# A change to a kernel

A Trainium2 kernel in raw Bass. Each change is traced through the code before it is run; then its result is given, and at the end why.

## The inputs

From the reference program:

~~~python
kernel_name = 'mk_xattn_ffn_d1_seqx_r8_0f091e'
~~~

The reference program's inputs, by name, type and shape:

~~~text
x: float32 [2, 512, 128]
ctx_1024: float32 [2, 77, 128]
mask_Bx1xSxS2_ik1: int32 [2, 1, 512, 77]
L0_xattn_Wv: float32 [8, 8]
L0_xattn_Wk: float32 [8, 8]
L0_xattn_Wq: float32 [8, 8]
L0_xattn_Wo: float32 [128, 128]
L0_xattn_bo: float32 [128]
L0_ffn_router_w: float32 [8, 128]
L0_ffn_w_fc: float32 [8, 512, 128]
L0_ffn_w_proj: float32 [8, 128, 512]
L0_ffn_shared_fc: float32 [512, 128]
L0_ffn_shared_proj: float32 [128, 512]
~~~

## The kernel

This version passes the check below. Parts that the changes do not touch are left out, as marked.

~~~python
from contextlib import ExitStack
import concourse.bass as bass
from concourse import mybir
F32 = mybir.dt.float32
F32R = mybir.dt.float32r
BF16 = mybir.dt.bfloat16
I32 = mybir.dt.int32
ALU = mybir.AluOpType
ACT = mybir.ActivationFunctionType
AX_X = mybir.AxisListType.X
P = 128
B, S, D = 2, 512, 128
NT = B * S // P
TB = S // P
H, HD = 16, 8
SK = 77
SKP = 80
UH = H // 2
JH = 4
NU = NT * 2
UPB = TB * 2
CH = UH * SKP // P
NE = 8
NN = NE + 1
FF = 512
# ... lines 26 to 32 stand in the diff
SMALL = 3 * HD
def xattn_moe(nc, x, ctx_t, mask, small, wo_r, bo, w_all, out):
    ctx = ExitStack()
    with ctx:
        def sb(name, shape, dt):
            return ctx.enter_context(nc.sbuf_tensor(name, shape, dt))
        def sem(name):
            return ctx.enter_context(nc.semaphore(name))
# ... lines 41 to 44 left out
        small_sb = sb("small_sb", [P, SMALL], F32)
        wo_sb = sb("wo_sb", [P, D + NE], F32)
        bo_sb = sb("bo_sb", [P, D], F32)
        ident = sb("ident", [P, P], F32)
        ident_bf = sb("ident_bf", [P, P], BF16)
        head_mask = sb("head_mask", [P, H], F32)
        group_mask = sb("group_mask", [P, JH], F32)
        minus_half = sb("minus_half", [P, TB], F32)
# ... lines 53 to 55 left out
        mv = sb("mv", [P, 2, NT, 2], F32)
        var_eps = sb("var_eps", [P, 2, NT], F32)
        rstd = sb("rstd", [P, 2, NT], F32)
        xn = sb("xn", [P, NT, D], F32)
        xn_hi = sb("xn_hi", [P, B, S], F32R)
        xn_lo = sb("xn_lo", [P, B, S], F32R)
        bd = sb("bd", [P, 3, H, HD], F32)
# ... lines 63 to 67 left out
        vblk_t = sb("vblk_t", [P, B, H, SKP], F32)
        vblk = sb("vblk", [P, B * 2 * CH, P], F32)
        mask_bias = sb("mask_bias", [P, NT, SK], BF16)
        s_max = sb("s_max", [P, 2, UH], F32)
        s_sum = sb("s_sum", [P, 2, UH], F32)
# ... lines 73 to 79 stand in the diff
        x2 = sb("x2", [P, NT, D], F32)
        xn2 = sb("xn2", [P, NT, D], F32)
        xn2_t = sb("xn2_t", [P, B, S], F32)
        x2_hi = sb("x2_hi", [P, B, S], F32R)
        x2_lo = sb("x2_lo", [P, B, S], F32R)
# ... lines 85 to 90 left out
        comb = sb("comb", [P, B, TB, NE], F32)
        root = sb("root", [P, B, TB, NE], F32)
        root_t = sb("root_t", [TB * NE, B, P], F32)
        w_raw = sb("w_raw", [P, 2, 2 * FF], F32)
        w_hi = sb("w_hi", [P, 2, 2 * FF], F32R)
        w_lo = sb("w_lo", [P, 2, 2 * FF], F32R)
        root_b = sb("root_b", [P, 2, B, S], F32)
        xs = sb("xs", [P, B, S], F32)
# ... lines 99 to 105 stand in the diff
        y_out = sb("y_out", [P, NT, D], F32)
        ps = ctx.enter_context(nc.psum_tensor("ps", [P, 8, 512], F32))
# ... lines 108 to 113 stand in the diff
        w_in = [sem("w_in0"), sem("w_in1")]
        root_in = [[sem(f"root_in{q}{h}") for h in range(B)] for q in range(2)]
# ... lines 116 to 123 stand in the diff
        kv_done, kv_read, kq_done, kblk_ready = (sem(n) for n in (
            "kv_done", "kv_read", "kq_done", "kblk_ready"))
        vt_done, vblk_ready = sem("vt_done"), sem("vblk_ready")
        score_done, max_done, sub_done, exp_done, sum_done, rec_done, norm_done = (sem(n) for n in (
            "score_done", "max_done", "sub_done", "exp_done", "sum_done", "rec_done", "norm_done"))
        pt_done, pt_read, pv_half, attn_read, proj_o = (sem(n) for n in (
            "pt_done", "pt_read", "pv_half", "attn_read", "proj_o"))
        x2_done, xt2_done, xn2_read, x2_hi_done, x2_lo_done = (sem(n) for n in (
            "x2_done", "xt2_done", "xn2_read", "x2_hi_done", "x2_lo_done"))
        logit_done, logit_read, rexp_done, comb_done, root_done, root_t_done, root_t_read = (
            sem(n) for n in ("logit_done", "logit_read", "rexp_done", "comb_done", "root_done",
                             "root_t_done", "root_t_read"))
        w_hi_done, w_lo_done = sem("w_hi_done"), sem("w_lo_done")
        xs_done, xs_hi_done, xs_lo_done = sem("xs_done"), sem("xs_hi_done"), sem("xs_lo_done")
        up_done, relu_done, square_done, hid_hi_done, hid_lo_done, down_done = (sem(n) for n in (
            "up_done", "relu_done", "square_done", "hid_hi_done", "hid_lo_done", "down_done"))
        y_read, y_t_done, y_ready = sem("y_read"), sem("y_t_done"), sem("y_ready")
        def at_least(eng, s, n):
            if not isinstance(n, int) or n > 0:
                eng.wait_ge(s, n)
        def heads_of(bank):
            return ps[:, bank, 0:JH * SK].rearrange("p (j k) -> p j k", k=SK)
        def slot_of(n):
            return (n + 1) % 2
        block = ctx.enter_context(nc.Block())
        @block.sync
        def _(sp):
# ... lines 151 to 153 left out
            sp.dma_start(x_sb[:, TB:NT, :], x_v[:, TB:NT, :]).then_inc(x_in[1], 16)
            sp.dma_start(wo_sb[:, :], wo_r).then_inc(wo_in, 16)
            sp.dma_start(bo_sb[:, :], bo.partition_broadcast(P)).then_inc(bo_in, 16)
            for n in range(2):
                sp.dma_start(w_raw[:, slot_of(n), :], w_all[n, :, :]).then_inc(w_in[slot_of(n)], 16)
            def load_w(n, slot):
                at_least(sp, w_lo_done, n - 1)
                sp.dma_start(w_raw[:, slot, :], w_all[n, :, :]).then_inc(w_in[slot], 16)
            def load_root(n, slot, h):
                at_least(sp, xs_done, 2 * (n - 1) + h - 3)
                sp.dma_start(root_b[:, slot, h, :],
                             root_dram[n - 1, h * S:(h + 1) * S].partition_broadcast(P))\
                  .then_inc(root_in[slot][h], 16)
            load_w(2, 1)
            for h in range(B):
                sp.wait_ge(root_t_read, h + 1)
                sp.dma_start(root_dram.rearrange("e (b t p) -> b t e p", b=B, t=TB)[h, :, :, :],
                             root_t[:, h, :]).then_inc(root_out[h], 16)
# ... lines 172 to 185 left out
        def _(pool):
            steps = [0]
            def link(ins):
# ... lines 189 to 215 stand in the diff
            root_inverse(1, 0, 1)
            for i in range(NE):
                last = pool.memset(prio[:, i:i + 1], float(NE - i))
            last.then_inc(const_ready, 1)
            pool.memset(vblk_t[:, :, :, SK:SKP], 0.0).then_inc(const_ready, 1)
# ... lines 221 to 228 stand in the diff
                pool.wait_ge(kv_read, 2)
                pool.tensor_tensor(vblk_t[:, b, :, 0:SK], v_t[:, b, :].unsqueeze(1).broadcast_to([P, H, SK]),
                                   head_mask[:, :].unsqueeze(2).broadcast_to([P, H, SK]),
                                   ALU.mult).then_inc(vblk_t_ready, 1)
            def split_lo(n, slot):
                pool.wait_ge(w_hi_done, n + 1)
                pool.tensor_tensor(w_lo[:, slot, :], w_raw[:, slot, :], w_hi[:, slot, :].bitcast(F32),
                                   ALU.subtract).then_inc(w_lo_done, 1)
            for k in range(NU):
# ... lines 238 to 240 left out
                if k == 4:
                    pool.wait_ge(bo_in, 16)
                    pool.wait_ge(x_in[0], 16)
                    pool.wait_ge(x_in[1], 16)
                    pool.tensor_tensor(x_bo[:, :, :], x_sb[:, :, :],
                                       bo_sb[:, :].unsqueeze(1).broadcast_to([P, NT, D]), ALU.add)\
# ... lines 247 to 253 stand in the diff
            pool.tensor_tensor(root[:, 0, :, :].rearrange("p t e -> p (t e)"),
                               comb[:, 0, :, :].rearrange("p t e -> p (t e)"),
                               plus_half[:, :], ALU.pow).then_inc(root_done, 1)
            root_inverse(3, 1, 1)
            def scale_x(n, slot, turn, h):
                m = 2 * (n - 1) + h
                pool.wait_ge(root_in[slot][h], 16 * turn)
# ... lines 261 to 275 stand in the diff
                          bass.AP(tensor=small.tensor, offset=0, ap=[[0, H], [SMALL, HD], [1, SMALL]]))\
                .then_inc(small_in, 16)
            act.dma_start(ctx_sb[:, :], ctx_t).then_inc(ctx_in, 16)
            act.wait_ge(kv_done, 1)
# ... lines 280 to 289 stand in the diff
                act.activation(prob[:, k % 2, :, :], s_sub[:, k % 2, :, :], ACT.Exp, scale=SCALE)\
                    .then_inc(exp_done, 1)
            def read_transposed(k):
                b, half, qt = k // UPB, k % UPB // TB, k % TB
                if b > 0:
                    act.wait_ge(pv_half, half + 1)
                at = 0
                for i, cnt in enumerate((3, CH - 3)):
                    act.wait_ge(pt_done, 2 * k + i + 1)
                    act.activation(prob_t[:, half, at:at + cnt, qt * P:(qt + 1) * P],
                                   ps[:, PROB_BANK[i], 0:cnt * P].rearrange("p (c q) -> p c q", q=P),
                                   ACT.Copy).then_inc(pt_read, 1)
                    at += cnt
            def read_attn(b):
                act.wait_ge(pv_half, 2 * b + 2)
                if b > 0:
# ... lines 306 to 312 stand in the diff
                act.activation(w_hi[:, slot, :], w_raw[:, slot, :], ACT.Copy).then_inc(w_hi_done, 1)
# ... lines 314 to 339 stand in the diff
                at_least(act, square_done, i - 1)
                act.activation(hid_r[:, f % 2, :], ps[:, f, :], ACT.Relu).then_inc(relu_done, 1)
# ... lines 342 to 371 stand in the diff
        @block.vector
        def _(dve):
            steps = [0]
            def link(ins):
                steps[0] += 1
                ins.then_inc(dve_step, 1)
                dve.wait_ge(dve_step, steps[0])
            def layer_norm_stats(which, src, g):
                for t in range(g * TB, (g + 1) * TB):
                    last = dve.bn_stats(stats[:, which, t, :], src[:, t, :])
                link(last)
                for t in range(g * TB, (g + 1) * TB):
                    last = dve.bn_aggr(mv[:, which, t, :], stats[:, which, t, :])
                link(last)
                dve.tensor_scalar(var_eps[:, which, g * TB:(g + 1) * TB], mv[:, which, g * TB:(g + 1) * TB, 1],
                                  EPS, None, ALU.add).then_inc(var_ready, 1)
# ... lines 388 to 403 stand in the diff
            dve.wait_ge(kq_done, 1)
            link(dve.tensor_tensor(
                kblk[:, :, :, :],
                ps[:, PROB_BANK[1], 0:B * SK].rearrange("p (b k) -> p b k", k=SK).unsqueeze(2)
                .broadcast_to([P, B, JH, SK]),
                group_mask[:, :].unsqueeze(1).unsqueeze(3).broadcast_to([P, B, JH, SK]), ALU.mult))
# ... lines 410 to 416 stand in the diff
                                  ps[:, 2 * (k % 2):2 * (k % 2) + 2, 0:JH * SK]
                                  .rearrange("p g (j k) -> p g j k", k=SK), AX_X, ALU.max)\
                    .then_inc(max_done, 1)
            def scores_sub(k):
                dve.wait_ge(max_done, k + 1)
                at_least(dve, exp_done, k - 1)
                dve.tensor_tensor(s_sub[:, k % 2, :, :].rearrange("p (g j) k -> p g j k", j=JH),
# ... lines 424 to 426 left out
                                  .broadcast_to([P, 2, JH, SK]), ALU.subtract).then_inc(sub_done, 1)
            def probs_sum(k):
                dve.wait_ge(exp_done, k + 1)
                dve.tensor_reduce(s_sum[:, k % 2, :], prob[:, k % 2, :, :], AX_X, ALU.add).then_inc(sum_done, 1)
# ... lines 431 to 434 left out
            def residual(b):
                dve.wait_ge(proj_o, b + 1)
                dve.wait_ge(xbo_ready, 1)
                dve.tensor_tensor(x2[:, b * TB:(b + 1) * TB, :],
                                  ps[:, MISC_BANK, :].rearrange("p (t d) -> p t d", d=D),
                                  x_bo[:, b * TB:(b + 1) * TB, :], ALU.add).then_inc(x2_done, 1)
                dve.wait_ge(x2_done, b + 1)
            def split_x2(b):
                dve.wait_ge(xn2_read, b + 1)
                dve.tensor_copy(x2_hi[:, b, :], xn2_t[:, b, :]).then_inc(x2_hi_done, 1)
                dve.wait_ge(x2_hi_done, b + 1)
                dve.tensor_tensor(x2_lo[:, b, :], xn2_t[:, b, :], x2_hi[:, b, :].bitcast(F32), ALU.subtract)\
                    .then_inc(x2_lo_done, 1)
            for k in range(NU + 1):
# ... lines 449 to 456 left out
                if k == 0:
                    dve.wait_ge(x_in[1], 16)
                    layer_norm_stats(0, x_sb, 1)
# ... lines 460 to 475 stand in the diff
                    .then_inc(logit_read, 1)
            def over_experts(a):
                return a.unsqueeze(2).broadcast_to([P, TB, NE])
            def router_top2(b):
# ... lines 480 to 493 left out
                link(dve.tensor_reduce(r_s[:, 5, :], r_a[:, :, :], AX_X, ALU.max))
                link(dve.tensor_tensor(r_a[:, :, :], r_a[:, :, :], over_experts(r_s[:, 5, :]), ALU.is_equal))
                link(dve.tensor_tensor(r_s[:, 6, :], r_s[:, 2, :], r_s[:, 4, :], ALU.add))
                link(dve.tensor_scalar(r_s[:, 6, :], r_s[:, 6, :], 1e-9, None, ALU.max))
                link(dve.reciprocal(r_s[:, 7, :], r_s[:, 6, :]))
# ... lines 499 to 514 stand in the diff
                dve.wait_ge(xs_done, m + 1)
                if not isinstance(n, int) or n > 1:
                    dve.wait_ge(up_done, FT * (2 * n + h - 1))
                dve.tensor_copy(xs_hi[:, h, :], xs[:, h, :]).then_inc(xs_hi_done, 1)
                dve.wait_ge(xs_hi_done, m + 1)
                dve.tensor_tensor(xs_lo[:, h, :], xs[:, h, :], xs_hi[:, h, :].bitcast(F32), ALU.subtract)\
                    .then_inc(xs_lo_done, 1)
            def split_w(n, slot, wturn):
# ... lines 523 to 551 stand in the diff
                                  ps[:, (PV_BANK, MISC_BANK)[h], :].rearrange("p (t d) -> p t d", d=D),
                                  x2[:, h * TB:(h + 1) * TB, :], ALU.add).then_inc(y_ready, 1)
        @block.tensor
        def _(pe):
# ... lines 556 to 559 left out
            pe.wait_ge(bd_ready, 3)
            pe.wait_ge(ctx_in, 16)
            def bd_of(i):
                return bd[:, i, :, :].rearrange("p h e -> p (h e)")
            pe.matmul(ps[:, PROB_BANK[0], 0:B * SK], lhsT=bd_of(0), rhs=ctx_sb[:, :], start=True, stop=True)
            pe.matmul(ps[:, PROB_BANK[0], 256:256 + B * SK], lhsT=bd_of(2), rhs=ctx_sb[:, :],
                      start=True, stop=True).then_inc(kv_done, 1)
            pe.wait_ge(kv_read, 1)
# ... lines 568 to 585 stand in the diff
                    r0, r1 = 32 * g, 32 * g + 32
                    dst = heads_of(2 * (k % 2) + i)
                    q = slice(qt * P, (qt + 1) * P)
                    pe.matmul(dst, lhsT=ident_bf[:, :],
                              rhs=mask_bias[:, b * TB + qt, :].unsqueeze(1).broadcast_to([P, JH, SK]),
                              start=True, stop=False)
                    last = three(dst, xn_hi[r0:r1, b, q], xn_lo[r0:r1, b, q],
                                 kblk_hi[r0:r1, b, :, :], kblk_lo[r0:r1, b, :, :], False, True)
                last.then_inc(score_done, 1)
            def transpose_probs(k):
# ... lines 596 to 602 stand in the diff
                                       rows[:, c * P:(c + 1) * P], ident[:, :])
                    if c in (2, CH - 1):
                        ins.then_inc(pt_done, 1)
            def pv(b, c):
                half = c // CH
                if c % CH == 0:
                    pe.wait_ge(pt_read, 2 * (UPB * b + TB * (half + 1)))
                    pe.wait_ge(vblk_ready, 5)
                    if b > 0 and c == 0:
                        pe.wait_ge(attn_read, b)
                ins = pe.matmul(ps[:, PV_BANK, :], lhsT=vblk[:, b * 2 * CH + c, :],
                                rhs=prob_t[:, half, c % CH, :], start=(c == 0), stop=(c == 2 * CH - 1))
                if c % CH == CH - 1:
                    ins.then_inc(pv_half, 1)
            def project_out(b):
                pe.wait_ge(attn_read, b + 1)
                if b == 0:
# ... lines 620 to 633 stand in the diff
                    transpose_x(1, xn, 1, PV_BANK, xt_done)
# ... lines 635 to 641 stand in the diff
                    at_least(pe, vblk_ready, r)
                    pe.wait_ge(const_ready, 2)
                    flat = vblk_t[:, :, :, :].rearrange("p b h k -> p (b h k)")
                    for j in range(4):
                        c = 4 * r + j
# ... lines 647 to 672 stand in the diff
                pe.wait_ge(root_done, b + 1)
                if b == 0:
                    pe.wait_ge(xn2_read, 2)
                else:
                    pe.wait_ge(root_t_read, b)
                pe.transpose(ps[0:TB * NE, MISC_BANK, 0:P], root[:, b, :, :].rearrange("p t e -> p (t e)"),
                             ident[:, :]).then_inc(root_t_done, 1)
# ... lines 680 to 685 stand in the diff
                if f == 0:
                    if first:
                        pe.wait_ge(x2_lo_done, h + 1)
                    else:
                        pe.wait_ge(xs_lo_done, 2 * (n - 1) + h + 1)
                hi, lo = (x2_hi, x2_lo) if first else (xs_hi, xs_lo)
                w = slice(f * P, (f + 1) * P)
                three(ps[:, f, :], w_hi[:, slot, w], w_lo[:, slot, w], hi[:, h, :], lo[:, h, :], True, True)\
# ... lines 694 to 730 stand in the diff
                bank = (PV_BANK, MISC_BANK)[h]
                for t in range(TB):
                    last = pe.transpose(ps[:, bank, t * P:(t + 1) * P], y_t[:, h, t * P:(t + 1) * P], ident[:, :])
                last.then_inc(y_t_done, 1)
def kernel(x, ctx_1024, mask_Bx1xSxS2_ik1, L0_xattn_Wv, L0_xattn_Wk, L0_xattn_Wq, L0_xattn_Wo, L0_xattn_bo,
# ... lines 736 to 739 left out
    up = np.concatenate([np.asarray(L0_ffn_shared_fc)[None], np.asarray(L0_ffn_w_fc)]).transpose(0, 2, 1)
    down = np.concatenate([np.asarray(L0_ffn_shared_proj)[None], np.asarray(L0_ffn_w_proj)])
    down = down.reshape(NN, D, FT, P).transpose(0, 3, 2, 1).reshape(NN, P, FF)
# ... lines 743 to 761 left out
~~~

## The check

Each version is built for the chip and then run in the instruction-level simulator with its race detector on. The run must end, and the outputs must be finite and agree with the reference within bounds. A version can fail by a data race, a semaphore race, a deadlock, NaN or inf, wrong values, a read of memory that it has not written, or a refusal by the build. The simulator fills memory that was never written with NaN and refuses most reads of bytes that still belong to an earlier tile. The race detector takes semaphore waits and drains, with what follows from them, as order. Queue order serves between TensorE's matmuls and transposes, except in the row-tile case below; on another engine it does not order a compute instruction's write after an earlier compute instruction's read, whatever the distance. It also counts as data races, when nothing orders them, two engines on one PSUM bank and 32-partition quadrant, reads included; two matmuls from different row tiles of one tiling mode into one bank and quadrant; and two Pool instructions in which different Q7 cores both read or both write the same 16 partitions, the cores being counted from each operand's start partition. A wait on an engine's compute instruction covers its earlier compute instructions. Most reads of SBUF or PSUM bytes last written under another tensor's name are refused, padding included.

## Change 1, to the kernel above

~~~diff
--- before.py
+++ after.py
@@ -26,7 +26,9 @@
 FT = FF // P
 BPN = B * FT
 NB = NN * BPN
-LAG = 2
+LAG = FT
+TLAG = 3
+PNR = 4
 EPS = 1e-5
 MASKED = -1e20
 SCALE = 1.0 / float(D) ** 0.5
@@ -73,7 +75,7 @@
         s_rec = sb("s_rec", [P, 2, UH], F32)
         s_sub = sb("s_sub", [P, 2, UH, SK], F32)
         prob = sb("prob", [P, 2, UH, SK], F32)
-        prob_n = sb("prob_n", [P, 2, UH, SKP], F32)
+        prob_n = sb("prob_n", [P, PNR, UH, SKP], F32)
         prob_t = sb("prob_t", [P, 2, CH, S], F32)
         attn_t = sb("attn_t", [P, S], F32)
         x_bo = sb("x_bo", [P, NT, D], F32)
@@ -99,7 +101,7 @@
         xs_hi = sb("xs_hi", [P, B, S], F32R)
         xs_lo = sb("xs_lo", [P, B, S], F32R)
         hid_r = sb("hid_r", [P, 2, S], F32)
-        hid = sb("hid", [P, 2, S], F32)
+        hid = sb("hid", [P, FT, S], F32)
         hid_hi = sb("hid_hi", [P, FT, S], F32R)
         hid_lo = sb("hid_lo", [P, FT, S], F32R)
         y_t = sb("y_t", [P, B, S], F32)
@@ -108,6 +110,7 @@
         PROB_BANK = (4, 5)
         Y_BANK = (4, 5)
         PV_BANK, MISC_BANK = 6, 7
+        X_BANK = (6, 7, 4, 5)
         x_in = [sem("x_in0"), sem("x_in1")]
         ctx_in, mask_in, small_in, wo_in, bo_in = (sem(n) for n in (
             "ctx_in", "mask_in", "small_in", "wo_in", "bo_in"))
@@ -116,8 +119,8 @@
         root_out = [sem("root_out0"), sem("root_out1")]
         out_done = sem("out_done")
         pool_step, dve_step = sem("pool_step"), sem("dve_step")
-        ident_ready, const_ready, bd_ready, group_ready = (sem(n) for n in (
-            "ident_ready", "const_ready", "bd_ready", "group_ready"))
+        ident_ready, const_ready, bd_ready, head_ready = (sem(n) for n in (
+            "ident_ready", "const_ready", "bd_ready", "head_ready"))
         bias_ready, xbo_ready, vblk_t_ready = sem("bias_ready"), sem("xbo_ready"), sem("vblk_t_ready")
         var_ready, rstd_ready, xn_ready = sem("var_ready"), sem("rstd_ready"), sem("xn_ready")
         xt_done, xn_hi_done, xn_lo_done = sem("xt_done"), sem("xn_hi_done"), sem("xn_lo_done")
@@ -189,27 +192,22 @@
                 steps[0] += 1
                 ins.then_inc(pool_step, 1)
                 pool.wait_ge(pool_step, steps[0])
-            link(pool.memset(ident[:, :], 0.0))
-            link(pool.affine_select(out=ident[:, :], in_=ident[:, :], compare_op=ALU.not_equal, fill=1.0,
-                                    base=0, pattern=[[-1, P]], channel_multiplier=1))
-            pool.tensor_copy(ident_bf[:, :], ident[:, :]).then_inc(ident_ready, 1)
-            link(pool.memset(minus_half[:, :], -0.5))
             link(pool.memset(head_mask[:, :], 1.0))
             link(pool.affine_select(out=head_mask[:, :], in_=head_mask[:, :], compare_op=ALU.is_ge, fill=0.0,
                                     base=0, pattern=[[-HD, H]], channel_multiplier=1))
-            link(pool.affine_select(out=head_mask[:, :], in_=head_mask[:, :], compare_op=ALU.is_ge, fill=0.0,
-                                    base=HD - 1, pattern=[[HD, H]], channel_multiplier=-1))
-            pool.wait_ge(small_in, 16)
-            for i in range(3):
-                pool.tensor_tensor(bd[:, i, :, :],
-                                   small_sb[:, i * HD:(i + 1) * HD].unsqueeze(1).broadcast_to([P, H, HD]),
-                                   head_mask[:, :].unsqueeze(2).broadcast_to([P, H, HD]),
-                                   ALU.mult).then_inc(bd_ready, 1)
+            pool.affine_select(out=head_mask[:, :], in_=head_mask[:, :], compare_op=ALU.is_ge, fill=0.0,
+                               base=HD - 1, pattern=[[HD, H]], channel_multiplier=-1).then_inc(head_ready, 1)
+            link(pool.memset(ident[:, :], 0.0))
+            pool.affine_select(out=ident[:, :], in_=ident[:, :], compare_op=ALU.not_equal, fill=1.0,
+                               base=0, pattern=[[-1, P]], channel_multiplier=1).then_inc(ident_ready, 1)
+            link(pool.memset(minus_half[:, :], -0.5))
             def root_inverse(i, which, g):
                 pool.wait_ge(var_ready, i + 1)
                 pool.tensor_tensor(rstd[:, which, g * TB:(g + 1) * TB], var_eps[:, which, g * TB:(g + 1) * TB],
                                    minus_half[:, :], ALU.pow).then_inc(rstd_ready, 1)
             root_inverse(0, 0, 0)
+            pool.wait_ge(ident_ready, 1)
+            pool.tensor_copy(ident_bf[:, :], ident[:, :]).then_inc(ident_ready, 1)
             pool.wait_ge(mask_in, 16)
             pool.tensor_scalar(mask_bias[:, :, :], mask_sb[:, :, :], 0.0, MASKED, ALU.is_equal, ALU.mult)\
                 .then_inc(bias_ready, 1)
@@ -221,8 +219,8 @@
             pool.memset(prob_n[:, :, :, SK:SKP], 0.0).then_inc(const_ready, 1)
             def normalise(k):
                 pool.wait_ge(rec_done, k + 1)
-                at_least(pool, pt_done, 2 * (k - 1))
-                pool.tensor_tensor(prob_n[:, k % 2, :, 0:SK], prob[:, k % 2, :, :],
+                at_least(pool, pt_done, 2 * (k - PNR + 1))
+                pool.tensor_tensor(prob_n[:, k % PNR, :, 0:SK], prob[:, k % 2, :, :],
                                    s_rec[:, k % 2, :].unsqueeze(2).broadcast_to([P, UH, SK]),
                                    ALU.mult).then_inc(norm_done, 1)
             def v_blocks(b):
@@ -247,7 +245,7 @@
                         .then_inc(xbo_ready, 1)
                 if k in (8, 10):
                     split_lo((k - 8) // 2, slot_of((k - 8) // 2))
-                if k == 13:
+                if k == 14:
                     root_inverse(2, 1, 0)
             pool.wait_ge(comb_done, 1)
             link(pool.memset(plus_half[:, :], 0.5))
@@ -261,15 +259,12 @@
                 at_least(pool, xs_lo_done, m - 1)
                 pool.tensor_tensor(xs[:, h, :], xn2_t[:, h, :], root_b[:, slot, h, :], ALU.mult)\
                     .then_inc(xs_done, 1)
-            def network(n, slot, turn):
-                if not isinstance(n, int) or n > 0:
-                    scale_x(n, slot, turn, 1)
-                    if not isinstance(n, int) or n < NN - 1:
-                        split_lo(n + 1, 1 - slot)
-                if not isinstance(n, int) or n < NN - 1:
-                    scale_x(n + 1, 1 - slot, turn + (1 - (1 - slot)), 0)
-            for n in range(NN):
-                network(n, slot_of(n), (n + 1) // 2)
+            scale_x(1, 0, 1, 0)
+            scale_x(1, 0, 1, 1)
+            for n in range(1, NN - 1):
+                for h in range(B):
+                    scale_x(n + 1, slot_of(n + 1), (n + 2) // 2, h)
+                split_lo(n + 1, slot_of(n + 1))
         @block.scalar
         def _(act):
             act.dma_start(small_sb[:, :],
@@ -280,10 +275,10 @@
             act.activation(k_t[:, :], ps[:, PROB_BANK[0], 0:B * SK], ACT.Copy).then_inc(kv_read, 1)
             act.activation(v_t[:, :, :].rearrange("p b k -> p (b k)"),
                            ps[:, PROB_BANK[0], 256:256 + B * SK], ACT.Copy).then_inc(kv_read, 1)
-            def xn_high(b, bank):
-                act.wait_ge(xt_done, b + 1)
-                act.activation(xn_hi[:, b, :], ps[:, bank, :], ACT.Copy).then_inc(xn_hi_done, 1)
-            xn_high(0, MISC_BANK)
+            for t in range(TB):
+                act.wait_ge(xt_done, t + 1)
+                act.activation(xn_hi[:, 0, t * P:(t + 1) * P], ps[:, X_BANK[t], 0:P], ACT.Copy)\
+                    .then_inc(xn_hi_done, 1)
             def exps(k):
                 act.wait_ge(sub_done, k + 1)
                 at_least(act, norm_done, k - 1)
@@ -306,7 +301,7 @@
                     act.wait_ge(proj_o, b)
                 act.activation(attn_t[:, :], ps[:, PV_BANK, :], ACT.Copy).then_inc(attn_read, 1)
             def read_xn2(b):
-                act.wait_ge(xt2_done, b + 1)
+                act.wait_ge(xt2_done, TB * (b + 1))
                 act.activation(xn2_t[:, b, :], ps[:, MISC_BANK, :], ACT.Copy).then_inc(xn2_read, 1)
             def split_hi(n, slot):
                 act.wait_ge(w_in[slot], 16)
@@ -314,26 +309,26 @@
             def router_exp(b):
                 act.wait_ge(logit_read, b + 1)
                 act.activation(r_exp[:, b, :, :], r_exp[:, b, :, :], ACT.Exp).then_inc(rexp_done, 1)
-            for k in range(NU + 2):
+            for k in range(NU + TLAG):
+                if k == 14:
+                    read_attn(0)
                 if k < NU:
                     exps(k)
                 if k == 3:
-                    xn_high(1, PV_BANK)
+                    act.wait_ge(xt_done, NT)
+                    act.activation(xn_hi[:, 1, :], ps[:, PV_BANK, :], ACT.Copy).then_inc(xn_hi_done, 1)
                 if 3 <= k < 8:
                     r = k - 3
                     act.wait_ge(vt_done, r + 1)
                     act.activation(vblk[:, 4 * r:4 * r + 4, :],
                                    ps[:, MISC_BANK, :].rearrange("p (c q) -> p c q", q=P), ACT.Copy)\
                         .then_inc(vblk_ready, 1)
-                if k >= 2:
-                    read_transposed(k - 2)
+                if k >= TLAG:
+                    read_transposed(k - TLAG)
                 if k in (8, 9):
                     split_hi(k - 8, slot_of(k - 8))
-                if k == 13:
-                    read_attn(0)
-            read_xn2(0)
-            read_attn(1)
-            router_exp(0)
+                if k == 17:
+                    read_xn2(0)
             def relu(n, h, f):
                 i = BPN * n + FT * h + f
                 act.wait_ge(up_done, i + 1)
@@ -342,30 +337,47 @@
             def square(n, h, f):
                 i = BPN * n + FT * h + f
                 act.wait_ge(relu_done, i + 1)
-                at_least(act, hid_lo_done, i - 1)
-                act.activation(hid[:, f % 2, :], hid_r[:, f % 2, :], ACT.Square).then_inc(square_done, 1)
-            def network(n):
+                at_least(act, hid_lo_done, i - 3)
+                act.activation(hid[:, f, :], hid_r[:, f % 2, :], ACT.Square).then_inc(square_done, 1)
+            def read_root(b):
+                act.wait_ge(root_t_done, b + 1)
+                act.activation(root_t[:, b, :], ps[0:TB * NE, MISC_BANK, 0:P], ACT.Copy).then_inc(root_t_read, 1)
+            relu(0, 0, 0)
+            router_exp(0)
+            relu(0, 0, 1)
+            square(0, 0, 0)
+            square(0, 0, 1)
+            read_attn(1)
+            relu(0, 0, 2)
+            square(0, 0, 2)
+            relu(0, 0, 3)
+            square(0, 0, 3)
+            read_xn2(1)
+            relu(0, 1, 0)
+            router_exp(1)
+            relu(0, 1, 1)
+            square(0, 1, 0)
+            read_root(0)
+            relu(0, 1, 2)
+            square(0, 1, 1)
+            relu(0, 1, 3)
+            square(0, 1, 2)
+            for n in range(1, NN):
                 for h in range(B):
                     for f in range(FT):
                         relu(n, h, f)
-                        square(n, h, f)
-                        extra(n, h, f)
-            def extra(n, h, f):
-                if (n, h, f) == (0, 0, 2):
-                    read_xn2(1)
-                if (n, h, f) == (0, 1, 0):
-                    router_exp(1)
-                if (n, h, f) == (0, 1, 1):
-                    act.wait_ge(root_t_done, 1)
-                    act.activation(root_t[:, 0, :], ps[0:TB * NE, MISC_BANK, 0:P], ACT.Copy).then_inc(root_t_read, 1)
-                if (n, h, f) == (1, 0, 1):
-                    act.wait_ge(comb_done, 2)
-                    act.activation(root[:, 1, :, :], comb[:, 1, :, :], ACT.Sqrt).then_inc(root_done, 1)
-                if (n, h, f) == (1, 0, 2):
-                    act.wait_ge(root_t_done, 2)
-                    act.activation(root_t[:, 1, :], ps[0:TB * NE, MISC_BANK, 0:P], ACT.Copy).then_inc(root_t_read, 1)
-            for n in range(NN):
-                network(n)
+                        if f > 0:
+                            square(n, h, f - 1)
+                        elif h > 0:
+                            square(n, h - 1, FT - 1)
+                        else:
+                            square(n - 1, B - 1, FT - 1)
+                        if (n, h, f) == (1, 0, 1):
+                            act.wait_ge(comb_done, 2)
+                            act.activation(root[:, 1, :, :], comb[:, 1, :, :], ACT.Sqrt).then_inc(root_done, 1)
+                        if (n, h, f) == (1, 0, 2):
+                            read_root(1)
+            square(NN - 1, B - 1, FT - 1)
             for h in range(B):
                 act.wait_ge(down_done, NB if h else NB - FT)
                 act.activation(y_t[:, h, :], ps[:, Y_BANK[h], :], ACT.Copy).then_inc(y_read, 1)
@@ -388,16 +400,17 @@
             def layer_norm_apply(i, which, src, dst, g):
                 dve.wait_ge(rstd_ready, i + 1)
                 for t in range(g * TB, (g + 1) * TB):
-                    last = dve.tensor_scalar(dst[:, t, :], src[:, t, :], mv[:, which, t, 0:1],
-                                             rstd[:, which, t:t + 1], ALU.subtract, ALU.mult)
-                last.then_inc(xn_ready, 1)
-            def xn_low(b, bank):
-                dve.wait_ge(xn_hi_done, b + 1)
-                dve.tensor_tensor(xn_lo[:, b, :], ps[:, bank, :], xn_hi[:, b, :].bitcast(F32),
-                                  ALU.subtract).then_inc(xn_lo_done, 1)
+                    dve.tensor_scalar(dst[:, t, :], src[:, t, :], mv[:, which, t, 0:1],
+                                      rstd[:, which, t:t + 1], ALU.subtract, ALU.mult).then_inc(xn_ready, 1)
+            dve.wait_ge(head_ready, 1)
+            dve.wait_ge(small_in, 16)
+            for i in range(3):
+                dve.tensor_tensor(bd[:, i, :, :],
+                                  small_sb[:, i * HD:(i + 1) * HD].unsqueeze(1).broadcast_to([P, H, HD]),
+                                  head_mask[:, :].unsqueeze(2).broadcast_to([P, H, HD]),
+                                  ALU.mult).then_inc(bd_ready, 1)
             dve.wait_ge(x_in[0], 16)
             layer_norm_stats(0, x_sb, 0)
-            dve.wait_ge(bd_ready, 1)
             link(dve.tensor_reduce(group_mask[:, :], head_mask[:, :].rearrange("p (g j) -> p j g", j=JH),
                                    AX_X, ALU.add))
             layer_norm_apply(0, 0, x_sb, xn, 0)
@@ -410,7 +423,10 @@
             link(dve.tensor_copy(kblk_hi[:, :, :, :], kblk[:, :, :, :]))
             dve.tensor_tensor(kblk_lo[:, :, :, :], kblk[:, :, :, :], kblk_hi[:, :, :, :].bitcast(F32),
                               ALU.subtract).then_inc(kblk_ready, 1)
-            xn_low(0, MISC_BANK)
+            for t in range(TB):
+                dve.wait_ge(xn_hi_done, t + 1)
+                dve.tensor_tensor(xn_lo[:, 0, t * P:(t + 1) * P], ps[:, X_BANK[t], 0:P],
+                                  xn_hi[:, 0, t * P:(t + 1) * P].bitcast(F32), ALU.subtract).then_inc(xn_lo_done, 1)
             def scores_max(k):
                 dve.wait_ge(score_done, k + 1)
                 dve.tensor_reduce(s_max[:, k % 2, :].rearrange("p (g j) -> p g j", j=JH),
@@ -460,16 +476,18 @@
                 if k == 1:
                     layer_norm_apply(1, 0, x_sb, xn, 1)
                 if k == 4:
-                    xn_low(1, PV_BANK)
-                if k == 13:
+                    dve.wait_ge(xn_hi_done, TB + 1)
+                    dve.tensor_tensor(xn_lo[:, 1, :], ps[:, PV_BANK, :], xn_hi[:, 1, :].bitcast(F32),
+                                      ALU.subtract).then_inc(xn_lo_done, 1)
+                if k == 15:
                     residual(0)
                     layer_norm_stats(1, x2, 0)
-                if k == 14:
+                if k == 16:
                     layer_norm_apply(2, 1, x2, xn2, 0)
             split_x2(0)
             def router_sub(b):
                 dve.wait_ge(logit_done, b + 1)
-                logits = ps[:, PV_BANK, 0:TB * NE].rearrange("p (t e) -> p t e", e=NE)
+                logits = ps[:, (MISC_BANK, PV_BANK)[b], 0:TB * NE].rearrange("p (t e) -> p t e", e=NE)
                 link(dve.tensor_reduce(r_s[:, 0, :], logits, AX_X, ALU.max))
                 dve.tensor_tensor(r_exp[:, b, :, :], logits,
                                   r_s[:, 0, :].unsqueeze(2).broadcast_to([P, TB, NE]), ALU.subtract)\
@@ -499,16 +517,15 @@
                 link(dve.tensor_tensor(r_a[:, :, :], r_a[:, :, :], r_b[:, :, :], ALU.add))
                 link(dve.tensor_tensor(r_c[:, :, :], r_p[:, :, :], over_experts(r_s[:, 7, :]), ALU.mult))
                 dve.tensor_tensor(comb[:, b, :, :], r_c[:, :, :], r_a[:, :, :], ALU.mult).then_inc(comb_done, 1)
-            dve.wait_ge(const_ready, 1)
-            router_sub(0)
-            router_top2(0)
-            def split_hid(n, h, f):
+            def hid_high(n, h, f):
                 i = BPN * n + FT * h + f
                 dve.wait_ge(square_done, i + 1)
                 at_least(dve, down_done, i - 3)
-                dve.tensor_copy(hid_hi[:, f, :], hid[:, f % 2, :]).then_inc(hid_hi_done, 1)
+                dve.tensor_copy(hid_hi[:, f, :], hid[:, f, :]).then_inc(hid_hi_done, 1)
+            def hid_low(n, h, f):
+                i = BPN * n + FT * h + f
                 dve.wait_ge(hid_hi_done, i + 1)
-                dve.tensor_tensor(hid_lo[:, f, :], hid[:, f % 2, :], hid_hi[:, f, :].bitcast(F32),
+                dve.tensor_tensor(hid_lo[:, f, :], hid[:, f, :], hid_hi[:, f, :].bitcast(F32),
                                   ALU.subtract).then_inc(hid_lo_done, 1)
             def split_xs(n, h):
                 m = 2 * (n - 1) + h
@@ -523,29 +540,49 @@
                 dve.wait_ge(w_in[slot], 16 * wturn)
                 dve.wait_ge(down_done, BPN * (n - 1))
                 dve.tensor_copy(w_hi[:, slot, :], w_raw[:, slot, :]).then_inc(w_hi_done, 1)
-            def network(n, slot, wturn):
+            dve.wait_ge(const_ready, 1)
+            router_sub(0)
+            router_top2(0)
+            hid_high(0, 0, 0)
+            hid_high(0, 0, 1)
+            hid_low(0, 0, 0)
+            hid_low(0, 0, 1)
+            residual(1)
+            layer_norm_stats(1, x2, 1)
+            hid_high(0, 0, 2)
+            layer_norm_apply(3, 1, x2, xn2, 1)
+            hid_low(0, 0, 2)
+            hid_high(0, 0, 3)
+            hid_low(0, 0, 3)
+            split_x2(1)
+            router_sub(1)
+            hid_high(0, 1, 0)
+            router_top2(1)
+            hid_high(0, 1, 1)
+            hid_low(0, 1, 0)
+            split_xs(1, 0)
+            hid_high(0, 1, 2)
+            hid_low(0, 1, 1)
+            hid_high(0, 1, 3)
+            hid_low(0, 1, 2)
+            for n in range(1, NN):
+                slot = slot_of(n)
                 for h in range(B):
                     for f in range(FT):
-                        split_hid(n, h, f)
-                        if (n, h, f) == (0, 0, 0):
-                            residual(1)
-                            layer_norm_stats(1, x2, 1)
-                        if (n, h, f) == (0, 0, 1):
-                            layer_norm_apply(3, 1, x2, xn2, 1)
-                        if (n, h, f) == (0, 0, 2):
-                            split_x2(1)
-                        if (n, h, f) == (0, 0, 3):
-                            router_sub(1)
-                        if (n, h, f) == (0, 1, 0):
-                            router_top2(1)
-                        if h == 0 and f == 2 and n > 0:
+                        hid_high(n, h, f)
+                        if f > 0:
+                            hid_low(n, h, f - 1)
+                        elif h > 0:
+                            hid_low(n, h - 1, FT - 1)
+                        else:
+                            hid_low(n - 1, B - 1, FT - 1)
+                        if h == 0 and f == 1:
                             split_xs(n, 1)
-                        if h == 0 and f == 3 and 0 < n < NN - 1:
-                            split_w(n + 1, 1 - slot, wturn)
-                        if h == 1 and f == 2 and n < NN - 1:
+                        if h == 0 and f == 3 and n < NN - 1:
+                            split_w(n + 1, 1 - slot, (n + 1) // 2 + 1)
+                        if h == 1 and f == 1 and n < NN - 1:
                             split_xs(n + 1, 0)
-            for n in range(NN):
-                network(n, slot_of(n), (n + 1) // 2 + 1)
+            hid_low(NN - 1, B - 1, FT - 1)
             for h in range(B):
                 dve.wait_ge(y_t_done, h + 1)
                 dve.tensor_tensor(y_out[:, h * TB:(h + 1) * TB, :],
@@ -568,18 +605,28 @@
             pe.matmul(ps[:, PROB_BANK[1], 0:B * SK], lhsT=bd_of(1), rhs=k_t[:, :],
                       start=True, stop=True).then_inc(kq_done, 1)
             def transpose_x(i, src, g, bank, done):
-                pe.wait_ge(xn_ready, i + 1)
                 for t in range(TB):
-                    last = pe.transpose(ps[:, bank, t * P:(t + 1) * P], src[:, g * TB + t, :], ident[:, :])
-                last.then_inc(done, 1)
+                    pe.wait_ge(xn_ready, TB * i + t + 1)
+                    pe.transpose(ps[:, bank, t * P:(t + 1) * P], src[:, g * TB + t, :], ident[:, :])\
+                        .then_inc(done, 1)
             pe.wait_ge(ident_ready, 1)
-            transpose_x(0, xn, 0, MISC_BANK, xt_done)
+            for t in range(TB):
+                pe.wait_ge(xn_ready, t + 1)
+                if X_BANK[t] == PROB_BANK[0]:
+                    pe.wait_ge(kv_read, 2)
+                if X_BANK[t] == PROB_BANK[1]:
+                    pe.wait_ge(kblk_ready, 1)
+                pe.transpose(ps[:, X_BANK[t], 0:P], xn[:, t, :], ident[:, :]).then_inc(xt_done, 1)
+            pe.wait_ge(ident_ready, 2)
             pe.wait_ge(bias_ready, 1)
             def scores(k):
                 b, half, qt = k // UPB, k % UPB // TB, k % TB
-                if k % UPB == 0:
-                    pe.wait_ge(xn_lo_done, b + 1)
+                if k < TB:
+                    pe.wait_ge(xn_lo_done, k + 1)
+                if k == 0:
                     pe.wait_ge(kblk_ready, 1)
+                if k == UPB:
+                    pe.wait_ge(xn_lo_done, TB + 1)
                 at_least(pe, sub_done, k - 1)
                 for i in range(2):
                     g = 2 * half + i
@@ -596,7 +643,7 @@
                 pe.wait_ge(norm_done, k + 1)
                 pe.wait_ge(const_ready, 3)
                 at_least(pe, pt_read, 2 * k)
-                rows = prob_n[:, k % 2, :, :].rearrange("p h k -> p (h k)")
+                rows = prob_n[:, k % PNR, :, :].rearrange("p h k -> p (h k)")
                 for c in range(CH):
                     i, at = (0, c) if c < 3 else (1, c - 3)
                     ins = pe.transpose(ps[:, PROB_BANK[i], at * P:(at + 1) * P],
@@ -620,14 +667,14 @@
                     pe.wait_ge(wo_in, 16)
                     pe.wait_ge(vblk_ready, 5)
                 else:
-                    pe.wait_ge(xn2_read, b)
+                    pe.wait_ge(logit_read, b)
                 for t in range(TB):
                     last = pe.matmul(ps[:, MISC_BANK, t * P:(t + 1) * P], lhsT=attn_t[:, t * P:(t + 1) * P],
                                      rhs=wo_sb[:, 0:D], start=True, stop=True)
                 last.then_inc(proj_o, 1)
             pv_at = {7: (0, (0, 1)), 8: (0, (2, 3)), 9: (0, (4,)), 11: (0, (5, 6)), 12: (0, (7, 8)), 13: (0, (9,)),
                      15: (1, (0, 1)), 16: (1, (2, 3)), 17: (1, (4,))}
-            for k in range(NU + 2):
+            for k in range(NU + TLAG):
                 if k < NU:
                     scores(k)
                 if k == 3:
@@ -635,7 +682,7 @@
                 if 3 <= k < 8:
                     r = k - 3
                     if r == 0:
-                        pe.wait_ge(xn_lo_done, 1)
+                        pe.wait_ge(xn_lo_done, TB)
                         pe.wait_ge(vblk_t_ready, 1)
                     if r == 2:
                         pe.wait_ge(vblk_t_ready, 2)
@@ -647,26 +694,25 @@
                         last = pe.transpose(ps[:, MISC_BANK, j * P:(j + 1) * P], flat[:, c * P:(c + 1) * P],
                                             ident[:, :])
                     last.then_inc(vt_done, 1)
-                if k >= 2:
-                    transpose_probs(k - 2)
+                if k >= TLAG:
+                    transpose_probs(k - TLAG)
                 if k in pv_at:
                     b, chunks = pv_at[k]
                     if k == 7:
-                        pe.wait_ge(xn_lo_done, 2)
+                        pe.wait_ge(xn_lo_done, TB + 1)
                     for c in chunks:
                         pv(b, c)
-                if k == 14:
+                if k == 15:
                     project_out(0)
-            pe.wait_ge(x2_done, 1)
-            transpose_x(2, xn2, 0, MISC_BANK, xt2_done)
-            for c in range(CH, 2 * CH):
-                pv(1, c)
+                if k == 17:
+                    pe.wait_ge(x2_done, 1)
+                    transpose_x(2, xn2, 0, MISC_BANK, xt2_done)
             def logits(b):
                 pe.wait_ge(xn2_read, b + 1)
-                if b == 0:
+                if b == 1:
                     pe.wait_ge(attn_read, 2)
                 for t in range(TB):
-                    last = pe.matmul(ps[:, PV_BANK, t * NE:(t + 1) * NE], lhsT=xn2_t[:, b, t * P:(t + 1) * P],
+                    last = pe.matmul(ps[:, (MISC_BANK, PV_BANK)[b], t * NE:(t + 1) * NE], lhsT=xn2_t[:, b, t * P:(t + 1) * P],
                                      rhs=wo_sb[:, D:D + NE], start=True, stop=True)
                 last.then_inc(logit_done, 1)
             def transpose_root(b):
@@ -680,6 +726,8 @@
             def up(n, slot, h, f):
                 i = BPN * n + FT * h + f
                 first = isinstance(n, int) and n == 0
+                if isinstance(i, int) and i < FT:
+                    pe.wait_ge(sub_done, NU - 1 + f // 2)
                 at_least(pe, relu_done, i - 3)
                 if h == 0 and f == 0:
                     pe.wait_ge(w_lo_done, n + 1)
@@ -694,37 +742,45 @@
                     .then_inc(up_done, 1)
             def down(n, slot, h, f):
                 i = BPN * n + FT * h + f
+                if isinstance(i, int) and i == 0:
+                    pe.wait_ge(pt_read, 2 * NU)
                 pe.wait_ge(hid_lo_done, i + 1)
                 w = slice(FF + f * P, FF + (f + 1) * P)
                 three(ps[:, Y_BANK[h], :], w_hi[:, slot, w], w_lo[:, slot, w], hid_hi[:, f, :], hid_lo[:, f, :],
                       isinstance(n, int) and n == 0 and f == 0, isinstance(n, int) and n == NN - 1 and f == FT - 1)\
                     .then_inc(down_done, 1)
-            def network(n, slot):
-                for j in range(BPN):
-                    up(n, slot, j // FT, j % FT)
-                    if j >= LAG:
-                        down(n, slot, (j - LAG) // FT, (j - LAG) % FT)
-                    elif not isinstance(n, int) or n > 0:
-                        down(n - 1, 1 - slot, 1, j + FT - LAG)
-                    extra(n, j)
-            def extra(n, j):
-                if (n, j) == (0, 0):
-                    project_out(1)
-                if (n, j) == (0, 2):
-                    pe.wait_ge(x2_done, 2)
-                    transpose_x(3, xn2, 1, MISC_BANK, xt2_done)
-                if (n, j) == (0, 3):
-                    logits(1)
-                if (n, j) == (0, 5):
-                    transpose_root(0)
-                if (n, j) == (1, 1):
-                    transpose_root(1)
             logits(0)
-            pe.wait_ge(sub_done, NU)
-            pe.wait_ge(pt_read, 2 * NU)
-            for n in range(NN):
-                network(n, slot_of(n))
-            for f in range(FT - LAG, FT):
+            up(0, 1, 0, 0)
+            up(0, 1, 0, 1)
+            for c in range(CH, 2 * CH):
+                pv(1, c)
+            up(0, 1, 0, 2)
+            project_out(1)
+            up(0, 1, 0, 3)
+            down(0, 1, 0, 0)
+            down(0, 1, 0, 1)
+            pe.wait_ge(x2_done, 2)
+            transpose_x(3, xn2, 1, MISC_BANK, xt2_done)
+            down(0, 1, 0, 2)
+            logits(1)
+            down(0, 1, 0, 3)
+            up(0, 1, 1, 0)
+            up(0, 1, 1, 1)
+            transpose_root(0)
+            up(0, 1, 1, 2)
+            up(0, 1, 1, 3)
+            for n in range(1, NN):
+                slot = slot_of(n)
+                for h in range(B):
+                    for f in range(FT):
+                        up(n, slot, h, f)
+                        if h > 0:
+                            down(n, slot, h - 1, f)
+                        else:
+                            down(n - 1, 1 - slot, B - 1, f)
+                        if (n, h, f) == (1, 0, 1):
+                            transpose_root(1)
+            for f in range(FT):
                 down(NN - 1, slot_of(NN - 1), 1, f)
             for h in range(B):
                 pe.wait_ge(y_read, h + 1)
~~~

### Trace

1. Hunks in order.
 - Constants: LAG=4, TLAG=3, PNR=4.
 - `prob_n` goes from 2 to 4 slots, `hid` from 2 to FT=4.
 - X_BANK=(6,7,4,5) is added; `group_ready` becomes `head_ready`.
 - Pool: head mask first, `ident_ready` counts 1 then 2, bd leaves, normalise uses k%4, `root_inverse(2)` at k=14, the scale/split tail is reordered.
 - ACT: four 128-column xn_hi pieces, lagged transposed reads, hand-ordered network 0, square one step behind relu.
 - DVE: bd, per-tile `xn_ready`, four xn_lo pieces, residual(0) at 15 and apply at 16, logits bank per b, hid_high/hid_low split.
 - PE: matching order, down four steps behind up.

2. Space. `prob_n` grows by 2·8·80·4 = 5120 bytes and `hid` by 4096. The large printed tiles (w_* 24576, prob_t 20480, vblk and vblk_t 20480, and so on) with estimates for the omitted ones come to roughly 199 KiB. The Trainium skill's SBUF page gives about 208 KiB usable. The exact total cannot be formed, but growth of 9 KiB does not reach the limit on this estimate.

3. Pool start. Does `v_blocks` read head_mask with no wait on the second affine_select? The next `link(pool.memset(ident...))` waits on a later Pool instruction, which covers it. `ident_bf` waits `ident_ready` 1 before reading ident. PE waits 1 for ident and 2 for ident_bf. DVE waits `head_ready` and `small_in` before bd and group_mask, and both bd inputs start at partition 0.

4. X_BANK. Bank 4 held K/V: `pe.wait_ge(kv_read, 2)` precedes its transpose. Bank 5 held kq: `kblk_ready` 1 follows DVE's kblk read. Could this deadlock? DVE does kblk before the xn_lo loop and needs only kq_done, which PE issued earlier. ACT reads bank t after `xt_done` t+1; DVE reads it after `xn_hi_done` t+1, so the two readers do not meet.
 Next writers: bank 6 by transpose_x(1) at k=3, after scores(3) waited `xn_lo_done` 4; bank 7 after `xn_lo_done` TB; banks 4 and 5 by transpose_probs(0), also at k=3. All four closed.

5. Counts. xn_ready reaches 4, 8, 12, 16, and transpose_x(i) waits 4i+t+1. xt_done reaches NT=8 before ACT reads bank 6. xn_hi_done and xn_lo_done become 5 for b=1; scores(8) waits 5. xt2_done is 4 then 8, matching `TB * (b + 1)`.

6. Attention. normalise(k) overwrites slot k%4 last read by unit k-4; `2 * (k - PNR + 1)` = 2(k-3) covers units 0..k-4. At k=4 it needs transpose_probs(0), issued at PE k=3.
 PE trip k needs pt_read 2(k-3), meaning ACT's read of unit k-4 at its trip k-1. pv(0,5) at 11 needs pt_read 16: unit 7 is read at ACT trip 10. ACT trip 11 needs pv_half 1 (PE 9); trip 15 needs pv_half 2 (PE 13). pv(1,0) at 15 needs pt_read 24 (ACT 14) and attn_read 1 (start of ACT 14). No cycle.

7. Does moving residual(0) to 15 stall Pool against DVE? Pool at 14 waits var_ready 3, which DVE gives at 15 after proj_o 1 from PE 15. PE 15 needs sub_done 14 and norm_done 13, both earlier. DVE 16 needs rstd_ready 3. Some loop bodies (lines 238-240 and 449-456) are left out. With the printed indices, Pool's event moves one trip and DVE's two, leaving more room for the reciprocal of unit 14 to precede the residual.

8. Bank 7 after the loop: transpose_x(2) after x2_done 1; logits(0) after xn2_read 1; project_out(1) after logit_read 1; transpose_x(3) after x2_done 2; transpose_root(0) after xn2_read 2. Bank 6 keeps the open pv(1) sum, and nothing else writes it: logits(0) is now in bank 7, and logits(1) waits attn_read 2.
 Banks 0 and 1 last held unit 14, banks 2 and 3 unit 15: `NU - 1 + f // 2` gives 15,15,16,16. Banks 4 and 5 wait pt_read 32.

9. Network 0 by hand. ACT: relu 0, router_exp(0), relu 1, squares 0 and 1, then read_attn(1), which needs pv(1,9), issued after two ups. DVE: router_sub(0) and top2(0), highs and lows 0 and 1, then residual(1), which needs project_out(1), before any down. PE's down 0 needs hid_lo_done 1, already before residual(1).
 DVE hid_high(0,1,0) needs square_done 5: ACT reaches it through relu i=5, whose up needs relu_done 2. read_root(0) needs transpose_root(0), after up i=5. split_xs(1,0) then waits on Pool and SP, which need only that read. No loop.

10. Network 1 head. ACT at (1,0,0) has relu i=8 needing square_done 7, given by the prologue. The (1,0,2) turn reaches read_root(1) after square i=9, needing hid_lo_done 6, also prologue. PE transpose_root(1) follows down(0,1,1), needing hid_lo 6; up i=10 and 11 need relu_done 7 and 8, and relu i=7 is in the prologue. DVE split_xs(1,1) may wait there without holding these. `root_done` has two incrementers; ACT's second comes after read_root(0), thus after PE's wait for the first, so the increments cannot swap.

11. Steady buffers. square(i) waits hid_lo_done i-3, freeing hid of i-4. hid_high(i) waits down_done i-3, freeing hid_hi/lo of i-4. relu(i) waits square_done i-1, freeing hid_r of i-2. up waits relu_done i-3 for its bank. PE trip j does up j then down j-4, whose hid_low was at DVE trip j-3.
 split_w(n+1) at (n,0,3) needs down_done 8n; down 8n-1 is PE's same trip and needs hid_low(n-1,1,3), done at DVE (n,0,0). The last trips end with four downs, and NB-FT still marks h=0 complete.

12. Pool tail. scale_x(n+1,0) needs split_xs(n,0), at DVE (n-1,1,1); scale_x(n+1,1) needs split_xs(n,1), at (n,0,1); split_lo(n+1) needs split_w at (n,0,3): the same order as DVE. Turns (n+2)//2 give n'=2:1, 3:2, 4:2, 8:4, matching two slots. SP's later loads are left out; load_w(4) needs split_lo(2), which needs from SP only earlier loads, that of root 2 among them, so ordinary ascending order does not lock.
 split_xs(n,1) waits up_done 8n before overwriting xs_hi[1].

13. Router scratch: does top2(1) overwrite r_a while comb(0) reads it? hid_low's wait on hid_hi_done lies between and covers that earlier DVE instruction.

14. No fault follows from the printed lines. The riskiest new access is the transpose into bank 5 while kq may still be read; `pe.wait_ge(kblk_ready, 1)` closes it. The remaining doubt is the unseen SP and DVE loop lines. The forecast is a pass.

Verdict before the run: it passes the check (chance of passing: 88 in 100).

### Result

The version passed the check.

## Why change 1 passed

A near version failed with a data race:

~~~text
PsumBankConflict: PSUM bank conflict (core 0): Activation READ(ps) and the earlier PE WRITE(ps) both use PSUM bank 7, partitions 0-31, and nothing orders them: the earlier instruction is PE instruction #7 and engine Activation is only synchronized with PE instructions through #4.
Prior Instruction I-1693 :  PE Matmult wait:S[xn_ready]>=4 out=[dt.float32@ps_set+3968:[[4096, 128], [1, 128]]] in=[dt.float32@ident_set:[[128, 128], [1, 128]], dt.float32@xn_set+384:[[1024, 128], [1, 128]]] start_tensor_calc=True stop_tensor_calc=True is_transpose=True tile_size=(128, 128) tile_position=(0, 0)  update:S[xt_done]++1
[cut]
~~~

From that version to this one:

~~~diff
--- before.py
+++ after.py
@@ -111,4 +111,5 @@
         Y_BANK = (4, 5)
         PV_BANK, MISC_BANK = 6, 7
+        X_BANK = (6, 7, 4, 5)
         x_in = [sem("x_in0"), sem("x_in1")]
         ctx_in, mask_in, small_in, wo_in, bo_in = (sem(n) for n in (
@@ -277,5 +278,5 @@
             for t in range(TB):
                 act.wait_ge(xt_done, t + 1)
-                act.activation(xn_hi[:, 0, t * P:(t + 1) * P], ps[:, MISC_BANK, t * P:(t + 1) * P], ACT.Copy)\
+                act.activation(xn_hi[:, 0, t * P:(t + 1) * P], ps[:, X_BANK[t], 0:P], ACT.Copy)\
                     .then_inc(xn_hi_done, 1)
             def exps(k):
@@ -425,5 +426,5 @@
             for t in range(TB):
                 dve.wait_ge(xn_hi_done, t + 1)
-                dve.tensor_tensor(xn_lo[:, 0, t * P:(t + 1) * P], ps[:, MISC_BANK, t * P:(t + 1) * P],
+                dve.tensor_tensor(xn_lo[:, 0, t * P:(t + 1) * P], ps[:, X_BANK[t], 0:P],
                                   xn_hi[:, 0, t * P:(t + 1) * P].bitcast(F32), ALU.subtract).then_inc(xn_lo_done, 1)
             def scores_max(k):
@@ -610,5 +611,11 @@
                         .then_inc(done, 1)
             pe.wait_ge(ident_ready, 1)
-            transpose_x(0, xn, 0, MISC_BANK, xt_done)
+            for t in range(TB):
+                pe.wait_ge(xn_ready, t + 1)
+                if X_BANK[t] == PROB_BANK[0]:
+                    pe.wait_ge(kv_read, 2)
+                if X_BANK[t] == PROB_BANK[1]:
+                    pe.wait_ge(kblk_ready, 1)
+                pe.transpose(ps[:, X_BANK[t], 0:P], xn[:, t, :], ident[:, :]).then_inc(xt_done, 1)
             pe.wait_ge(ident_ready, 2)
             pe.wait_ge(bias_ready, 1)
~~~

The risk lies in cutting the first x transpose into four pieces, each handed to ScalarE while TensorE writes the next. In the passing version `X_BANK = (6, 7, 4, 5)` gives each piece its own bank: `pe.transpose(ps[:, X_BANK[t], 0:P], ...)` writes one bank while `act` reads another.

In the near version all four went to `MISC_BANK`, bank 7, at columns t·128. The message names the pair. PE #7 waits `xn_ready>=4` and writes offset 3968 = 7·512 + 384, which is t = 3. Activation reads bank 7, ordered with PE only through #4. Three K/V/kq matmuls precede the transposes, so #4 is t = 0, what `act.wait_ge(xt_done, 1)` covers.

The rule, in the message and in the Trainium skill's PSUM page, goes by bank and 32-partition quadrant: disjoint columns still collide. The page also describes a hardware error and wrong data.

Banks 4 and 5 had earlier readers, so the change adds `pe.wait_ge(kv_read, 2)` and `pe.wait_ge(kblk_ready, 1)`; dropping either is not run.

The trace in hindsight. The forecast was right. Step 4 decided it, by following each X_BANK bank through its earlier reader, its two readers and its next writer. It did not state that one shared bank would let a later transpose meet the read of an earlier piece, the fault that the near version shows (the t = 3 write against a read ordered only after t = 0). One detail in step 8 is false: it lists `transpose_x(2, ...)` under "after the loop", but PE issues it inside the loop, at `if k == 17:`; its wait on `x2_done` 1 is as stated, and the slip does not change the forecast. Step 2's total of roughly 199 KiB rested on estimates for omitted tiles, and steps 7 and 12 leaned on left-out loop and SP lines; the pass settles those doubts for the build and simulator only.

To carry over. When a PSUM transfer is cut into pieces that are read while later pieces are still being written, check that the pieces lie in different banks, because disjoint columns of one bank and quadrant still collide. For each bank borrowed, find the wait on its previous reader.
